# A change to a kernel

A Trainium2 kernel in raw Bass. Each change is traced through the code before it is run; then its result is given, and at the end why.

## The inputs

From the reference program:

~~~python
kernel_name = 'mk_seq_postln_d1_jaxref_r4_5794e5'
~~~

The reference program's inputs, by name, type and shape:

~~~text
L0_attn_x: float32 [16, 512, 256]
L0_attn_w_in: float32 [768, 256]
L0_attn_w_out: float32 [256, 256]
L0_ffn_wf: float32 [256, 256]
L0_ffn_uf: float32 [256, 256]
L0_ffn_bf: float32 [256]
L0_ffn_wi: float32 [256, 256]
L0_ffn_ui: float32 [256, 256]
L0_ffn_bi: float32 [256]
L0_ffn_wc: float32 [256, 256]
L0_ffn_uc: float32 [256, 256]
L0_ffn_bc: float32 [256]
L0_ffn_wo: float32 [256, 256]
L0_ffn_uo: float32 [256, 256]
L0_ffn_bo: float32 [256]
L0_ffn_in_c: float32 [256]
~~~

## The kernel

This version passes the check below. Parts that the changes do not touch are left out, as marked.

~~~python
import numpy as np
import concourse.bass as bass
from concourse import mybir
from contextlib import ExitStack
B, S, E = 16, 512, 256
H = 16
D = E // H
WIN = 128
NB = S // WIN
KC = E // 128
QUADS = H // 4
EPS = 1e-5
MASKED = -1e30
ROWS_Q = ((0, 0, 2), (2 * D, 0, 1))
ROWS_K = ((0, 0, 1), (D, 0, 2))
ROW_TILE = 3 * D
N_TILES = 8
ROW_BIAS = ROW_TILE + N_TILES
SLOPE_PARTS = 3
ROW_MAX = ROW_BIAS + SLOPE_PARTS
K_MAXIMA = ROW_MAX
K_SCORES = ROW_MAX + 1
PITCH = D + 1
VCOLS = H * PITCH + 16
SLOTS = 16
SC_LAG = 7
STACK_DMAS = 8
MAXROW_DMAS = 2
def build(nc, x, xt, w_in, w_out, w_gates, u_gates, b_gates, w_o, u_o, b_o, in_c, q_rows, k_rows, q_slopes, out):
    F32, F32R, BF16 = mybir.dt.float32, mybir.dt.float32r, mybir.dt.bfloat16
    ACT, ALU, AX = mybir.ActivationFunctionType, mybir.AluOpType, mybir.AxisListType
    ctx = ExitStack()
    with ctx:
        def sb(name, shape, dt=F32):
            return ctx.enter_context(nc.sbuf_tensor(name, shape, dt))
        def sem(name):
            return ctx.enter_context(nc.semaphore(name))
# ... lines 38 to 51 left out
        max_rows = sb("max_rows", [16, 128], F32R)
        ctx_raw = sb("ctx_raw", [128, S])
        rden = sb("rden", [128, 16])
        o_tok = sb("o_tok", [128, NB, E])
        oT = sb("oT", [128, 2, KC, S], F32R)
        x_res = sb("x_res", [128, NB, E])
        y = sb("y", [128, NB, E])
        stats = sb("stats", [128, NB, 6])
        mean_var = sb("mean_var", [128, 2, NB, 2])
        var_eps = sb("var_eps", [128, NB])
        rstd = sb("rstd", [128, 2, NB])
        shift = sb("shift", [128, 2, NB])
        minus_mean = sb("minus_mean", [128, NB])
        x1T = sb("x1T", [128, 2, KC, S], F32R)
        gate = sb("gate", [128, 4, S])
        c2 = sb("c2", [128, KC, S])
        cT = sb("cT", [128, 2, KC, S], F32R)
        bias_raw = sb("bias_raw", [128, 3, KC])
        bias_half = sb("bias_half", [128, 2, KC])
        inc_sb = sb("inc_sb", [128, KC])
        bo_sb = sb("bo_sb", [128, E])
        minus_half = sb("minus_half", [128, NB])
        slope_sb = sb("slope_sb", [128, H // 2])
        ident = sb("ident", [128, 128])
        ident_r = sb("ident_r", [128, 128], F32R)
        mask = sb("mask", [128, 2 * WIN])
        banks = [ctx.enter_context(nc.psum_tensor(f"bank{i}", [128, S], F32)) for i in range(8)]
        MX, SC = banks[0:2], banks[2:4]
        PAIRS = banks[4:6], banks[6:8]
        q_rows_raw = Pt[:, 4, 0:S]
        k_rows_raw = Pt[:, 5, 0:S]
        cu = qk_parts[:, 0, :, :, :].rearrange("p a b s -> p a (b s)").rearrange("p a (n e) -> p a n e", n=NB)
        x_hidden = gate[:, 0:3, :]
        parts2 = (x1T, oT)
        ring = (y[:, :, :], xt_raw[:, :, :].rearrange("p a b -> p (a b)").rearrange("p (n e) -> p n e", n=NB),
                o_tok[:, :, :], x_res[:, :, :])
        z_ring = [Pt[:, i, :].rearrange("p (n e) -> p n e", n=NB) for i in range(4)]
        h_ring = [c2[:, :, :], gate[:, 0:2, :]]
        x1_dram = nc.dram_tensor("x1_dram", [B, S, E], F32).ap()
        parts_dram = nc.dram_tensor("parts_dram", [2, 2, 2, H // 2, 2, D, S], F32).ap()
        tok = "(n p) e -> p n e"
        win_in, weights_in, small_in, rows_in = [sem(f"win_in{n}") for n in range(3)], sem("weights_in"), sem("small_in"), sem("rows_in")
        xt_in, xres_in, x1_out, x1_in = sem("xt_in"), sem("xres_in"), sem("x1_out"), [sem(f"x1_in{i}") for i in range(4)]
        parts_out = [[sem(f"{which}_parts_out{c}") for which in ("q", "k")] for c in range(2)]
        stacked = [sem(f"stacked{g}") for g in range(QUADS)]
        maxrow = [sem(f"maxrow{g}") for g in range(QUADS)]
        q_rows_done, k_rows_done, win_hi, win_lo, w_halved = sem("q_rows_done"), sem("k_rows_done"), sem("win_hi"), sem("win_lo"), sem("w_halved")
        out_sem = [sem(f"out{i}") for i in range(4)]
        const_ready, const_step, v_ones, w_hi, w_lo, c_init = (
            sem(n) for n in ("const_ready", "const_step", "v_ones", "w_hi", "w_lo", "c_init"))
        c0_set, c0_hi, c0_lo = sem("c0_set"), sem("c0_hi"), sem("c0_lo")
        first_rows, first_key_rows = sem("first_rows"), sem("first_key_rows")
        waits_passed = sem("waits_passed")
        bias_ready = sem("bias_ready")
        mx_ready, sc_ready, mt_ready, pv_ready, ct_ready, v_ready, qk_ready, ot_ready, op_ready, xt_ready, f_ready = (
            sem(n) for n in ("mx_ready", "sc_ready", "mt_ready", "pv_ready", "ct_ready", "v_ready", "qk_ready",
                             "ot_ready", "op_ready", "xt_ready", "f_ready"))
        exp_done, ctx_done, maxrow_done, v_done, qkhi_done, othi_done, x1hi_done, gate_done, chi_done, xhi_done = (
            sem(n) for n in ("exp_done", "ctx_done", "maxrow_done", "v_done", "qkhi_done", "othi_done", "x1hi_done",
                             "gate_done", "chi_done", "xhi_done"))
        red_done, rden_done, o_done, qklo_done, otlo_done, y_done, stat_done, mv_done, x1_done = (
            sem(n) for n in ("red_done", "rden_done", "o_done", "qklo_done", "otlo_done", "y_done",
                             "stat_done", "mv_done", "x1_done"))
        x1lo_done, kept_done, taken_done, c_done, clo_done, xlo_done = (
            sem(n) for n in ("x1lo_done", "kept_done", "taken_done", "c_done", "clo_done", "xlo_done"))
        masked_done, vareps_done, rstd_done, shift_done = sem("masked_done"), sem("vareps_done"), sem("rstd_done"), sem("shift_done")
        half_ready = sem("half_ready")
        wo_done = sem("wo_done")
        cu_ready, cu_sum, cuhi_done, culo_done = sem("cu_ready"), sem("cu_sum"), sem("cuhi_done"), sem("culo_done")
        t2_ready, t2hi, t2lo, o2_ready, h_done, z_done, st2, mv2, ve2, rs2, sh2, fin2 = (
            sem(n) for n in ("t2_ready", "t2hi", "t2lo", "o2_ready", "h_done", "z_done", "st2", "mv2", "ve2", "rs2", "sh2", "fin2"))
        block = ctx.enter_context(nc.Block())
        w_stage = Pt[:, 0:4, :].rearrange("p a b -> p (a b)")
        win_stage = w_stage[:, 0:1536].rearrange("p (c n) -> p c n", c=KC)
        STAGED = ((Wout, w_stage[:, 1536:2048]), (Wg, w_stage[:, 2048:3584]),
                  (Wo, w_stage[:, 3584:4096]), (Ug, gate[:, 0:3, :].rearrange("p a b -> p (a b)")), (Uo, ctx_raw[:, :]))
        def real(t):
            return 0 <= t < B
        def wait(eng, s, per, t, k):
            if t < 0:
                return
            k, t = (per, B - 1) if t >= B else (k, t)
            if per * t + k > 0:
                eng.wait_ge(s, per * t + k)
        FIRST_DMAS = 24
        def refilled(eng, t, g):
            if g:
                wait(eng, stacked[g], 16 * STACK_DMAS, t, 16 * STACK_DMAS)
            elif t == 0:
                eng.wait_ge(first_rows, 16 * FIRST_DMAS)
            elif t > 0:
                eng.wait_ge(stacked[0], 16 * STACK_DMAS * t)
        def first_refill(queue, which, part, row):
            dst = (Qs, Ks)[which]
            for head in range(4):
                r = 64 * (head % 2) + row
                queue.dma_start(dst[r:r + D, head // 2, :].bitcast(F32),
                                qk_parts[D * head:D * head + D, 0, which, part, :].bitcast(F32)).then_inc(first_rows, 16)
        def first_parts(queue, which):
            for part in range(2):
                queue.dma_start(parts_dram[0, 0, which, 4:8, part, :, :],
                                qk_parts[64:128, 0, which, part, :].bitcast(F32)).then_inc(parts_out[0][which], 16)
        def before(t, g):
            return (t, g - 1) if g else (t - 1, QUADS - 1)
        def scored_at(t, slot):
            u = SLOTS * t + slot - SC_LAG
            return u // SLOTS, u % SLOTS // 4, u % 4
        def freed(eng, *users):
            for s, per, t, k in users:
                if real(t):
                    wait(eng, s, per, t, k)
                    return
        T2 = MX, SC
        LAST_GATES = (*PAIRS[1], *MX, *SC)
        ORDER = (B - 1, *range(B - 1))
        def pairs_of(t):
            return PAIRS[t % 2], PAIRS[1 - t % 2]
        def pair_half(s):
            return s // 2, s % 2
        def probabilities(g, hh):
            return Pt[:, 4 * (g % 2) + hh, :]
        def steps(eng, step, last=B):
            for t in range(B):
                step(t, t // 4, t % 4)
        @block.sync
        def _(sp):
            v = "(c p) n -> p c n"
            sp.dma_start(xt_raw[:, :, :], xt[0].rearrange("(c p) s -> p c s", p=128)).then_inc(xt_in, 16)
            sp.dma_start(q_rows_raw, q_rows).then_inc(rows_in, 16)
            sp.dma_start(k_rows_raw, k_rows).then_inc(rows_in, 16)
            sp.dma_start(slope_sb[:, :], q_slopes).then_inc(rows_in, 16)
            for n in range(1, 3):
                sp.dma_start(win_stage[:, :, E * n:E * n + E], w_in.rearrange(v, p=128)[:, :, E * n:E * n + E]).then_inc(win_in[n], 16)
            sp.dma_start(bias_raw[:, :, :], b_gates).then_inc(small_in, 16)
            sp.dma_start(inc_sb[:, :], in_c).then_inc(small_in, 16)
# ... lines 187 to 193 left out
            def parts_to_dram(t, c):
                for g in (2 * c, 2 * c + 1):
                    refilled(sp, t - 2, g)
                for which in range(2):
                    wait(sp, qklo_done, 4, t, 2 * c + which + 1)
                    for part in range(2):
                        sp.dma_start(parts_dram[t % 2, c, which, :, part, :, :],
                                     qk_parts[:, c, which, part, :].bitcast(F32)).then_inc(parts_out[c][which], 16)
            def stack(t, g):
                c, b = g // 2, 2 * (g % 2)
                wait(sp, sc_ready, 32, t - 1, 8 * g + 8)
                if t == 0:
                    sp.wait_ge(q_rows_done, 2 * g + 2)
                    sp.wait_ge(k_rows_done, g)
                for which, (dst, groups) in enumerate(((Qs, ROWS_Q), (Ks, ROWS_K))):
                    wait(sp, parts_out[c][which], 32, t, 32)
                    src = parts_dram[t % 2, c, which].rearrange("(b o) l d s -> o (l d) b s", o=2)
                    for odd in range(2):
                        for r, part, n in groups:
                            sp.dma_start(dst[64 * odd + r:64 * odd + r + n * D, 2 * g:2 * g + 2, :].bitcast(F32),
                                         src[odd, part * D:(part + n) * D, b:b + 2, :]).then_inc(stacked[g], 16)
            def max_to_stack(t, g):
                wait(sp, maxrow_done, 4, t, g + 1)
                for odd in range(2):
                    r = 64 * odd + ROW_MAX
                    sp.dma_start(Qs[r:r + 1, 2 * g:2 * g + 2, :].bitcast(F32),
                                 max_rows[8 * odd:8 * odd + 8, :].bitcast(F32)).then_inc(maxrow[g], 16)
            def load_xt(t):
                wait(sp, xlo_done, 2, t - 1, 2)
                sp.dma_start(xt_raw[:, :, :], xt[t].rearrange("(c p) s -> p c s", p=128)).then_inc(xt_in, 16)
            def iteration(t):
                p1, p2, n1, now = real(t - 1), real(t - 2), real(t + 1), real(t)
                if p1: max_to_stack(t - 1, 3)
                if t > 0 and now: stack(t, 1)
                if p2:
                    wait(sp, y_done, 2, t - 3, 2)
                    sp.dma_start(x_res[:, :, :], x[t - 2].rearrange(tok, p=128)).then_inc(xres_in, 16)
                if real(t + 2): load_xt(t + 2)
                if now:
                    stack(t, 2)
                    max_to_stack(t, 0)
                    stack(t, 3)
                if n1: parts_to_dram(t + 1, 0)
                if now: max_to_stack(t, 1)
                if p2 and t - 2 < B - 1:
                    wait(sp, x1_done, 4, t - 2, 4)
                    sp.dma_start(x1_dram[t - 2].rearrange(tok, p=128), y[:, :, :]).then_inc(x1_out, 16)
                if n1: stack(t + 1, 0)
                if now: max_to_stack(t, 2)
                if n1: parts_to_dram(t + 1, 1)
            load_xt(1)
            sp.wait_ge(q_rows_done, 2)
            sp.wait_ge(qkhi_done, 1)
            first_refill(sp, 0, 0, 0)
            first_refill(sp, 0, 0, 2 * D)
            sp.wait_ge(qklo_done, 1)
            first_refill(sp, 0, 1, D)
            sp.wait_ge(first_key_rows, 1)
            sp.wait_ge(qklo_done, 2)
            first_refill(sp, 1, 1, 2 * D)
            first_parts(sp, 0)
            stack(0, 1)
            parts_to_dram(0, 1)
            for t in range(B + 2):
                iteration(t)
            def load(u, i):
                sp.dma_start(ring[i], x1_dram[ORDER[u]].rearrange(tok, p=128)).then_inc(x1_in[i], 16)
            def move(u, rnd, i):
                if u + 4 < B:
                    sp.wait_ge(z_done, u + 1)
                    load(u + 4, i)
                if u > 0:
                    store(u - 1)
            def store(u):
                sp.wait_ge(fin2, 4 * u + 4)
                sp.dma_start(out[ORDER[u]].rearrange(tok, p=128), z_ring[u % 4]).then_inc(out_sem[u % 4], 16)
            sp.wait_ge(x1_out, 16 * (B - 1))
            sp.wait_ge(xlo_done, 2 * B)
            load(1, 1)
            sp.wait_ge(ot_ready, 2 * B)
            load(2, 2)
            sp.wait_ge(y_done, 2 * B)
            load(3, 3)
            steps(sp, move, B - 4)
            store(B - 1)
            for i in range(4):
                sp.wait_ge(out_sem[i], 16 * B // 4)
        @block.gpsimd
        def _(pool):
            gp = nc.gpsimd
            gp.memset(ident[:, :], 0.0).then_inc(const_step, 1)
            gp.memset(mask[:, :], 0.0).then_inc(const_step, 1)
            gp.memset(minus_half[:, :], -0.5).then_inc(const_step, 1)
            pool.wait_ge(const_step, 3)
            gp.affine_select(out=ident[:, :], in_=ident[:, :], compare_op=ALU.not_equal, fill=1.0, base=0,
                             pattern=[[-1, 128]], channel_multiplier=1).then_inc(const_step, 1)
            own, prev = mask[:, WIN:2 * WIN], mask[:, 0:WIN]
            gp.affine_select(out=own, in_=own, compare_op=ALU.is_ge, fill=MASKED, base=0,
                             pattern=[[-1, WIN]], channel_multiplier=1).then_inc(const_ready, 1)
            gp.affine_select(out=prev, in_=prev, compare_op=ALU.is_ge, fill=MASKED, base=0,
                             pattern=[[1, WIN]], channel_multiplier=-1).then_inc(const_ready, 1)
            pool.wait_ge(const_step, 4)
            gp.tensor_copy(ident_r[:, :], ident[:, :]).then_inc(const_ready, 1)
            gp.memset(Vp[:, :, :], 1.0).then_inc(v_ones, 1)
            pool.wait_ge(rows_in, 48)
            pool.wait_ge(win_lo, 3)
            for g in range(1, QUADS):
                gp.tensor_copy(Ks[:, 2 * g:2 * g + 2, :], k_rows_raw.unsqueeze(1).to_broadcast([128, 2, S])).then_inc(k_rows_done, 1)
            for n, (dst, src) in enumerate(STAGED):
                pool.wait_ge(w_hi, n + 1)
                gp.tensor_tensor(dst[:, 1, :, :].rearrange("p a b -> p (a b)"), src,
                                 dst[:, 0, :, :].rearrange("p a b -> p (a b)").bitcast(F32), ALU.subtract).then_inc(w_lo, 1)
            for j in range(KC):
                pool.wait_ge(c0_hi, j + 1)
                gp.tensor_tensor(cT[:, 1, j, :], c2[:, j, :], cT[:, 0, j, :].bitcast(F32), ALU.subtract).then_inc(c0_lo, 1)
            def window(t, g, hh):
                p4 = probabilities(g, hh).rearrange("p (j c) -> p j c", c=256)
                wait(pool, exp_done, 32, t, 8 * g + 4 * (hh // 2) + 3 + hh % 2)
                gp.affine_select(out=p4[:, :, 0:128], in_=p4[:, :, 0:128], compare_op=ALU.is_ge, fill=0.0, base=0,
                                 pattern=[[0, 4], [1, 128]], channel_multiplier=-1)
                gp.affine_select(out=p4[:, 0:3, 128:256], in_=p4[:, 0:3, 128:256], compare_op=ALU.is_ge, fill=0.0, base=0,
                                 pattern=[[0, 3], [-1, 128]], channel_multiplier=1).then_inc(masked_done, 1)
            def inverse_std(t):
                wait(pool, mv_done, 4, t, 4)
                gp.tensor_scalar(var_eps[:, :], mean_var[:, 0, :, 1], EPS, None, ALU.add).then_inc(vareps_done, 1)
                wait(pool, vareps_done, 1, t, 1)
                wait(pool, x1_done, 4, t - 1, 4)
                gp.tensor_scalar(minus_mean[:, :], mean_var[:, 0, :, 0], -1.0, None, ALU.mult).then_inc(rstd_done, 1)
                gp.tensor_tensor(rstd[:, 0, :], var_eps[:, :], minus_half[:, :], ALU.pow).then_inc(rstd_done, 1)
                wait(pool, rstd_done, 2, t, 2)
                gp.tensor_tensor(shift[:, 0, :], minus_mean[:, :], rstd[:, 0, :], ALU.mult).then_inc(shift_done, 1)
            def c_lo(t, j):
                wait(pool, chi_done, 2, t, j + 1)
                gp.tensor_tensor(cT[:, 1, j, :], c2[:, j, :], cT[:, 0, j, :].bitcast(F32), ALU.subtract).then_inc(clo_done, 1)
            def iteration(t):
                p1, p2, now = real(t - 1), real(t - 2), real(t)
                if p1:
                    for hh in range(4):
                        window(t - 1, 2, hh)
                    if t == B: inverse_std(t - 2)
                    for hh in range(2):
                        window(t - 1, 3, hh)
# ... lines 336 to 351 left out
            def second(t, rnd, i):
                if t >= 2:
                    pool.wait_ge(fin2, 4 * t - 4)
                pool.wait_ge(mv2, 4 * t + 4)
                if t >= 1:
                    pool.wait_ge(sh2, t)
                gp.tensor_scalar(var_eps[:, :], mean_var[:, i % 2, :, 1], EPS, None, ALU.add).then_inc(ve2, 1)
                gp.tensor_scalar(minus_mean[:, :], mean_var[:, i % 2, :, 0], -1.0, None, ALU.mult).then_inc(ve2, 1)
                pool.wait_ge(ve2, 2 * t + 2)
                gp.tensor_tensor(rstd[:, i % 2, :], var_eps[:, :], minus_half[:, :], ALU.pow).then_inc(rs2, 1)
                pool.wait_ge(rs2, t + 1)
                gp.tensor_tensor(shift[:, i % 2, :], minus_mean[:, :], rstd[:, i % 2, :], ALU.mult).then_inc(sh2, 1)
            steps(pool, second)
        @block.scalar
        def _(act):
            sc = nc.scalar
            def weights_hi(n):
                dst, src = STAGED[n]
                if n >= 3:
                    sc.activation(src, src, ACT.Copy, scale=0.5).then_inc(w_halved, 1)
                    act.wait_ge(w_halved, n - 2)
                sc.activation(dst[:, 0, :, :].rearrange("p a b -> p (a b)"), src, ACT.Copy).then_inc(w_hi, 1)
            def win_hi_part(n):
                act.wait_ge(win_in[n], 16)
                sc.activation(Win[:, 0, :, E * n:E * n + E], win_stage[:, :, E * n:E * n + E], ACT.Copy).then_inc(win_hi, 1)
            def x_hi(t, c):
                if c == 0:
                    wait(act, xt_in, 16, t, 16)
                    wait(act, v_ready, 2, t - 2, 2)
                sc.activation(xT[:, t % 2, 0, c, :], xt_raw[:, c, :], ACT.Copy).then_inc(xhi_done, 1)
            def qk_hi(t, k, bank):
                wait(act, parts_out[k // 2][k % 2], 32, t - 1, 32)
                wait(act, qk_ready, 4, t, k + 1)
                sc.activation(qk_parts[:, k // 2, k % 2, 0, :], bank[:, :], ACT.Copy,
                              scale=float(D) ** -0.5 if k % 2 == 0 else 1.0).then_inc(qkhi_done, 1)
            def v_out(t, half, bank):
                if half == 0:
                    wait(act, pv_ready, 4, t - 1, 4)
                wait(act, v_ready, 2, t, half + 1)
                sc.activation(Vp[:, 2 * half:2 * half + 2, 0:H * PITCH].rearrange("p n (h d) -> p n h d", d=PITCH)[:, :, :, 0:D],
                              bank[:, :].rearrange("p (n h d) -> p n h d", n=2, h=H), ACT.Copy).then_inc(v_done, 1)
            def exps(t, g, s):
                pair, a = pair_half(s)
                n = S - WIN * a
                if s == 0:
                    wait(act, pv_ready, 4, t, g - 1)
                for odd in range(2):
                    wait(act, sc_ready, 32, t, 8 * g + 2 * s + odd + 1)
                    sc.activation(probabilities(g, 2 * pair + odd)[:, S * a:S * a + n], SC[odd][:, 0:n], ACT.Exp).then_inc(exp_done, 1)
            def max_row(t, g, bank):
                pt, pg = before(t, g)
                wait(act, maxrow[pg], 16 * MAXROW_DMAS, pt, 16 * MAXROW_DMAS)
                wait(act, mt_ready, 4, t, g + 1)
                sc.activation(max_rows[:, :], bank[0:16, 0:128], ACT.Copy, scale=-1.0).then_inc(maxrow_done, 1)
            def ctx_out(t, g, bank):
                wait(act, pv_ready, 4, t, g + 1)
                wait(act, ct_ready, 4, t, g)
                sc.activation(ctx_raw[:, :], bank[:, :], ACT.Copy).then_inc(ctx_done, 1)
            def ot_hi(t, c, bank):
                if c == 0:
                    wait(act, op_ready, 2, t - 1, 2)
                wait(act, ot_ready, 2, t, c + 1)
                sc.activation(oT[:, 0, c, :], bank[:, :], ACT.Copy).then_inc(othi_done, 1)
            def layernorm(t):
                wait(act, shift_done, 1, t, 1)
                for n in range(NB):
                    sc.activation(y[:, n, :], y[:, n, :], ACT.Identity, bias=shift[:, 0, n:n + 1],
                                  scale=rstd[:, 0, n:n + 1]).then_inc(x1_done, 1)
            def x1_hi(t, c, bank):
                if c == 0:
                    wait(act, f_ready, 6, t - 1, 6)
                wait(act, xt_ready, 2, t, c + 1)
                sc.activation(x1T[:, 0, c, :], bank[:, :], ACT.Copy).then_inc(x1hi_done, 1)
            def gates(t, k, bank):
                j, which = k // 3, k % 3
                wait(act, c_done, 2, t, 1 if k > 3 else 0)
                wait(act, f_ready, 6, t, k + 1)
                bank = LAST_GATES[k] if t == B - 1 else bank
                if which < 2:
                    ins = sc.activation(gate[:, k if k == 3 else which, :], bank[:, :], ACT.Tanh, bias=bias_half[:, which, j:j + 1], scale=0.5)
                else:
                    ins = sc.activation(gate[:, which, :], bank[:, :], ACT.Tanh, bias=bias_raw[:, which, j:j + 1])
                ins.then_inc(gate_done, 1)
            def c_hi(t, j):
                wait(act, f_ready, 6, t, 6)
                wait(act, c_done, 2, t, j + 1)
                sc.activation(cT[:, 0, j, :], c2[:, j, :], ACT.Copy).then_inc(chi_done, 1)
# ... lines 439 to 441 left out
                def attend(slot):
                    st, g, s = scored_at(t, slot)
                    if (st, g, s) == (0, 0, 0): act.wait_ge(w_lo, 5)
                    if real(st): exps(st, g, s)
# ... lines 446 to 495 left out
            def hi2(u):
                if u == 1:
                    act.wait_ge(op_ready, 2 * B)
                else:
                    act.wait_ge(wo_done, u - 1)
                for c in range(KC):
                    act.wait_ge(t2_ready, 2 * (u - 1) + c + 1)
                    sc.activation(parts2[u % 2][:, 0, c, :], T2[u % 2][c][:, :], ACT.Copy).then_inc(t2hi, 1)
# ... lines 504 to 528 left out
                c_hi(t - 2, 1)
                ctx_out(t, 3, MX[1])
                gates(t - 1, 0, A0)
                gates(t - 1, 1, A1)
                gates(t - 1, 2, B0)
                gates(t - 1, 3, B1)
                ot_hi(t, 0, MX[0])
                ot_hi(t, 1, MX[1])
                gates(t - 1, 4, A0)
                gates(t - 1, 5, A1)
                c_hi(t - 1, 0)
                c_hi(t - 1, 1)
                hi2(1)
                layernorm(t)
                x1_hi(t, 0, A0)
                x1_hi(t, 1, A1)
                for k in range(6):
                    gates(t, k, None)
                for j in range(KC):
                    c_hi(t, j)
            sc.dma_start(win_stage[:, :, 0:E], w_in.rearrange("(c p) n -> p c n", p=128)[:, :, 0:E]).then_inc(win_in[0], 16)
            for c in range(KC):
                x_hi(0, c)
            for n in range(3):
                win_hi_part(n)
            act.wait_ge(rows_in, 48)
            sc.activation(Ks[:, 0:2, :], k_rows_raw.unsqueeze(1).to_broadcast([128, 2, S]), ACT.Copy).then_inc(first_key_rows, 1)
            qk_hi(0, 0, banks[6])
            qk_hi(0, 1, banks[7])
            act.wait_ge(first_key_rows, 1)
            act.wait_ge(qkhi_done, 2)
            first_refill(sc, 1, 0, 0)
            qk_hi(0, 2, banks[4])
            first_refill(sc, 1, 0, D)
            qk_hi(0, 3, banks[5])
            act.wait_ge(qklo_done, 2)
            first_parts(sc, 1)
            act.wait_ge(weights_in, 80)
            for n in range(5):
                weights_hi(n)
            act.wait_ge(bias_ready, 1)
            act.wait_ge(c_init, 1)
            act.wait_ge(small_in, 48)
            for j in range(KC):
                sc.activation(c2[:, j, :], c2[:, j, :], ACT.Copy, scale=inc_sb[:, j:j + 1]).then_inc(c0_set, 1)
            for j in range(KC):
                act.wait_ge(c0_set, j + 1)
                sc.activation(cT[:, 0, j, :], c2[:, j, :], ACT.Copy).then_inc(c0_hi, 1)
            act.wait_ge(v_ones, 1)
            for t in range(B):
                iteration(t)
            last_sequences()
            def hidden(t, rnd, i):
                if 2 < t + 1 < B:
                    hi2(t + 1)
                if t >= 3:
                    layernorm2(t - 2, i - 2)
                if t >= 2:
                    act.wait_ge(z_done, t - 1)
                for a in range(2):
                    act.wait_ge(o2_ready, 2 * t + (a + 1))
                    sc.activation(h_ring[i % 2][:, a, :], banks[4 + 2 * (i % 2) + a][:, :], ACT.Tanh).then_inc(h_done, 1)
                if t == 2:
                    layernorm2(t - 2, i - 2)
            def layernorm2(t, i):
                act.wait_ge(sh2, t + 1)
                z = z_ring[i % 4]
                for n in range(NB):
                    sc.activation(z[:, n, :], z[:, n, :], ACT.Identity, bias=shift[:, i % 2, n:n + 1],
                                  scale=rstd[:, i % 2, n:n + 1]).then_inc(fin2, 1)
            hi2(2)
            for a in range(2):
                act.wait_ge(cu_sum, a + 1)
                sc.activation(cu[:, 0, 2 * a:2 * a + 2, :], x_hidden[:, a, :].rearrange("p (n e) -> p n e", n=2), ACT.Copy).then_inc(cuhi_done, 1)
            steps(act, hidden)
            layernorm2(B - 2, B - 2)
            layernorm2(B - 1, B - 1)
        @block.vector
        def _(dve):
            ve = nc.vector
            def minus_hi(out_, in_, hi, scale=1.0):
                return ve.scalar_tensor_tensor(out_, in_, scale, hi.bitcast(F32), op0=ALU.mult, op1=ALU.subtract)
            def win_lo_part(n):
                dve.wait_ge(win_hi, n + 1)
                minus_hi(Win[:, 1, :, E * n:E * n + E], win_stage[:, :, E * n:E * n + E], Win[:, 0, :, E * n:E * n + E]).then_inc(win_lo, 1)
            def query_rows(pair):
                ve.tensor_scalar(Qs[:, pair, :], q_rows_raw, slope_sb[:, pair:pair + 1], None, ALU.add).then_inc(q_rows_done, 1)
            def x_lo(t, c):
                wait(dve, xhi_done, 2, t, c + 1)
                minus_hi(xT[:, t % 2, 1, c, :], xt_raw[:, c, :], xT[:, t % 2, 0, c, :]).then_inc(xlo_done, 1)
            def qk_lo(t, k, bank):
                wait(dve, qkhi_done, 4, t, k + 1)
                minus_hi(qk_parts[:, k // 2, k % 2, 1, :], bank[:, :], qk_parts[:, k // 2, k % 2, 0, :],
                         float(D) ** -0.5 if k % 2 == 0 else 1.0).then_inc(qklo_done, 1)
            def maxima(t, g, s):
                pair, a = pair_half(s)
                if s == 0:
                    wait(dve, mt_ready, 4, t, g - 1)
                for odd in range(2):
                    wait(dve, mx_ready, 32, t, 8 * g + 2 * s + odd + 1)
                    for n in (2 * a, 2 * a + 1):
                        at, keys = 8 * odd + 4 * pair + n, slice(0 if n else WIN, 2 * WIN)
                        raw = MX[odd][:, 256 * (n % 2):256 * (n % 2) + 256][:, keys]
                        ins = ve.tensor_tensor_reduce(out=raw, in0=raw, in1=mask[:, keys], scale=1.0, scalar=MASKED,
                                                      op0=ALU.add, op1=ALU.max, accum_out=max_q[:, g % 2, at:at + 1])
                    ins.then_inc(red_done, 1)
            def normalise(t, g, bank):
                c4 = bank[:, :].rearrange("p (n h d) -> p n h d", n=NB, h=4)
                wait(dve, ct_ready, 4, t, g + 1)
                wait(dve, o_done, 4, t, g)
                ve.reciprocal(rden[:, :].rearrange("p (n h) -> p n h", n=NB), c4[:, :, :, D]).then_inc(rden_done, 1)
                wait(dve, rden_done, 4, t, g + 1)
                wait(dve, ot_ready, 2, t - 1, 2)
                o4 = o_tok[:, :, 4 * D * g:4 * D * (g + 1)].rearrange("p n (h d) -> p n h d", h=4)
                r4 = rden[:, :].rearrange("p (n h) -> p n h", n=NB).unsqueeze(3).to_broadcast([128, NB, 4, D])
                ve.tensor_tensor(o4, c4[:, :, :, 0:D], r4, ALU.mult).then_inc(o_done, 1)
            def ot_lo(t, c, bank):
                wait(dve, othi_done, 2, t, c + 1)
                minus_hi(oT[:, 1, c, :], bank[:, :], oT[:, 0, c, :]).then_inc(otlo_done, 1)
            def residual(t, half, bank):
                if half == 0:
                    wait(dve, xres_in, 16, t, 16)
                    wait(dve, xt_ready, 2, t - 1, 2)
                    wait(dve, x1_out, 16, t - 1, 16)
                wait(dve, op_ready, 2, t, half + 1)
                ve.tensor_tensor(y[:, 2 * half:2 * half + 2, :], bank[:, :].rearrange("p (n e) -> p n e", n=2),
                                 x_res[:, 2 * half:2 * half + 2, :], ALU.add).then_inc(y_done, 1)
            def statistics(t, half):
                for n in (2 * half, 2 * half + 1):
                    wait(dve, y_done, 2, t, half + 1)
                    ve.bn_stats(stats[:, n, :], y[:, n, :]).then_inc(stat_done, 1)
            def moments(t):
                for n in range(NB):
                    wait(dve, stat_done, 4, t, n + 1)
                    ve.bn_aggr(mean_var[:, 0, n, :], stats[:, n, :]).then_inc(mv_done, 1)
            def x1_lo(t, c, bank):
                wait(dve, x1hi_done, 2, t, c + 1)
                minus_hi(x1T[:, 1, c, :], bank[:, :], x1T[:, 0, c, :]).then_inc(x1lo_done, 1)
            def forget(t, j):
                wait(dve, gate_done, 6, t, 3 * j + 1)
                wait(dve, c_done, 2, t - 1, j + 1)
                ve.scalar_tensor_tensor(gate[:, 3 * j, :], gate[:, 3 * j, :], 1.0, c2[:, j, :], op0=ALU.add, op1=ALU.mult).then_inc(kept_done, 1)
            def take_in(t, j):
                wait(dve, gate_done, 6, t, 3 * j + 3)
                ve.scalar_tensor_tensor(gate[:, 1, :], gate[:, 1, :], 1.0, gate[:, 2, :], op0=ALU.add, op1=ALU.mult).then_inc(taken_done, 1)
                wait(dve, kept_done, 2, t, j + 1)
                wait(dve, taken_done, 2, t, j + 1)
                wait(dve, chi_done, 2, t - 1, j + 1)
                wait(dve, clo_done, 2, t - 1, j + 1)
                ve.scalar_tensor_tensor(c2[:, j, :], gate[:, 3 * j, :], 0.5, gate[:, 1, :], op0=ALU.mult, op1=ALU.add).then_inc(c_done, 1)
            def update(t, j):
                forget(t, j)
                take_in(t, j)
            def c_lo(t, j):
                wait(dve, chi_done, 2, t, j + 1)
                minus_hi(cT[:, 1, j, :], c2[:, j, :], cT[:, 0, j, :]).then_inc(clo_done, 1)
# ... lines 685 to 687 left out
                def attend(slot):
                    maxima(t, slot // 4, slot % 4)
# ... lines 690 to 734 left out
            def lo2(u):
                for c in range(KC):
                    dve.wait_ge(t2hi, 2 * (u - 1) + c + 1)
                    minus_hi(parts2[u % 2][:, 1, c, :], T2[u % 2][c][:, :], parts2[u % 2][:, 0, c, :]).then_inc(t2lo, 1)
            def last_sequences():
# ... lines 740 to 755 left out
                c_lo(t - 2, 0)
                c_lo(t - 2, 1)
                normalise(t, 3, MX[0])
                update(t - 1, 0)
                ot_lo(t, 0, MX[0])
                ot_lo(t, 1, MX[1])
                update(t - 1, 1)
                c_lo(t - 1, 0)
                c_lo(t - 1, 1)
                residual(t, 0, MX[0])
                residual(t, 1, MX[1])
                statistics(t, 0)
                statistics(t, 1)
                moments(t)
                lo2(1)
                x1_lo(t, 0, A0)
                x1_lo(t, 1, A1)
                update(t, 0)
                update(t, 1)
                for j in range(KC):
                    c_lo(t, j)
            ve.memset(c2[:, :, :], 2.0).then_inc(c_init, 1)
            for c in range(KC):
                x_lo(0, c)
            for n in range(3):
                win_lo_part(n)
            dve.wait_ge(rows_in, 48)
            for pair in range(2):
                query_rows(pair)
            qk_lo(0, 0, banks[6])
            qk_lo(0, 1, banks[7])
            for pair in range(2, H // 2):
                query_rows(pair)
            qk_lo(0, 2, banks[4])
            qk_lo(0, 3, banks[5])
            dve.wait_ge(small_in, 48)
            ve.tensor_scalar(bias_half[:, :, :], bias_raw[:, 0:2, :], 0.5, None, ALU.mult).then_inc(bias_ready, 1)
            for t in range(B):
                iteration(t)
            last_sequences()
            def finish(t, rnd, i):
                if t == 1:
                    lo2(3)
                elif 3 < t + 1 < B:
                    lo2(t + 1)
                if t >= 4:
                    dve.wait_ge(out_sem[i], 16 * rnd)
                dve.wait_ge(h_done, 2 * t + 2)
                ve.tensor_tensor(z_ring[i], h_ring[i % 2].rearrange("p a (n e) -> p (a n) e", e=E), ring[i], ALU.add).then_inc(z_done, 1)
                dve.wait_ge(z_done, t + 1)
                for n in range(NB):
                    ve.bn_stats(stats[:, n, :], z_ring[i][:, n, :]).then_inc(st2, 1)
                if t >= 2:
                    dve.wait_ge(sh2, t - 1)
                for n in range(NB):
                    dve.wait_ge(st2, 4 * t + (n + 1))
                    ve.bn_aggr(mean_var[:, i % 2, n, :], stats[:, n, :]).then_inc(mv2, 1)
            lo2(2)
            for a in range(2):
                dve.wait_ge(cu_ready, a + 1)
                ve.tensor_tensor(x_hidden[:, a, :].rearrange("p (n e) -> p n e", n=2), SC[a][:, :].rearrange("p (n e) -> p n e", n=2),
                                 bo_sb[:, :].unsqueeze(1).to_broadcast([128, 2, E]), ALU.add).then_inc(cu_sum, 1)
            for a in range(2):
                dve.wait_ge(cuhi_done, a + 1)
                minus_hi(cu[:, 1, 2 * a:2 * a + 2, :], x_hidden[:, a, :].rearrange("p (n e) -> p n e", n=2),
                         cu[:, 0, 2 * a:2 * a + 2, :]).then_inc(culo_done, 1)
            steps(dve, finish)
        @block.tensor
        def _(pe):
            te = nc.tensor
            PASSES = ((0, 0), (0, 1), (1, 0))
            LOW, HIGH = slice(0, 64), slice(64, 128)
            halves = [0]
            def product(out_, pairs, s, first=True, last=True):
                todo = [(w(a), m(b)) for w, m in pairs for a, b in PASSES]
                for n, (w, m) in enumerate(todo):
                    ins = te.matmul(out_, w, m, start=(first and n == 0), stop=(last and n == len(todo) - 1))
                if s is not None:
                    ins.then_inc(s, 1)
            def abreast(p, q, turn, s, opens=True):
                rows = (LOW, HIGH) if turn == 0 else (HIGH, LOW)
                if turn == 1:
                    pe.wait_ge(half_ready, halves[0])
                for n in range(len(p)):
                    for (out_, w, m), r in zip((p[n], q[n]), rows):
                        final = turn == 1 and n == len(p) - 1
                        ins = te.matmul(out_, w(r), m(r), start=(turn == 0 and opens and n == 0), stop=final, skip_group_check=True)
                        if final:
                            ins.then_inc(s, 1)
                if turn == 0:
                    halves[0] += 1
                    ins.then_inc(half_ready, 1)
            def raw_scores(t, g, s):
                pair, a = pair_half(s)
                if s == 0:
                    refilled(pe, t, g)
                for n in (2 * a, 2 * a + 1):
                    keys = slice(0 if n else WIN, 2 * WIN)
                    for odd in range(2):
                        if n == 2 * a:
                            wait(pe, red_done, 32, t, 8 * g + 2 * s + odd - 1)
                        rows = slice(64 * odd, 64 * odd + K_MAXIMA)
                        first = (n - 1) * WIN + keys.start
                        ins = te.matmul(MX[odd][:, 256 * (n % 2):256 * (n % 2) + 256][:, keys],
                                        Qs[rows, 2 * g + pair, n * WIN:(n + 1) * WIN], Ks[rows, 2 * g + pair, first:(n + 1) * WIN],
                                        start=True, stop=True)
                        if n % 2:
                            ins.then_inc(mx_ready, 1)
            def max_transpose(t, g, bank):
                wait(pe, red_done, 32, t, 8 * g + 8)
                te.matmul(bank[0:16, 0:128], max_q[:, g % 2, :], ident[:, :], start=True, stop=True).then_inc(mt_ready, 1)
            def scores(t, g, s):
                pair, a = pair_half(s)
                if s == 0:
                    wait(pe, maxrow[g], 16 * MAXROW_DMAS, t, 16 * MAXROW_DMAS)
                for j in (2 * a, 2 * a + 1):
                    width = min(2 * WIN, S - j * WIN)
                    for odd in range(2):
                        if j == 2 * a:
                            wait(pe, exp_done, 32, t, 8 * g + 2 * s + odd - 1)
                        rows = slice(64 * odd, 64 * odd + K_SCORES)
                        ins = te.matmul(SC[odd][:, 256 * (j % 2):256 * (j % 2) + width], Ks[rows, 2 * g + pair, j * WIN:(j + 1) * WIN],
                                        Qs[rows, 2 * g + pair, j * WIN:j * WIN + width], start=True, stop=True)
                        if j % 2:
                            ins.then_inc(sc_ready, 1)
            def values(t, g, bank):
                wait(pe, masked_done, 16, t, 4 * g + 4)
                if g == 0:
                    wait(pe, v_done, 2, t, 2)
                for j in range(NB):
                    width = min(2 * WIN, S - j * WIN)
                    for hh in range(4):
                        h = 4 * g + hh
                        ins = te.matmul(bank[32 * hh:32 * hh + 32, j * WIN:j * WIN + width], Vp[:, j, PITCH * h:PITCH * h + 32],
                                        probabilities(g, hh)[:, 256 * j:256 * j + width], start=(j == 0), stop=(j == NB - 1),
                                        skip_group_check=True)
                ins.then_inc(pv_ready, 1)
            def ctx_transpose(t, g, bank):
                wait(pe, ctx_done, 4, t, g + 1)
                for n in range(NB):
                    ins = te.transpose(bank[:, WIN * n:WIN * (n + 1)], ctx_raw[:, WIN * n:WIN * (n + 1)], ident[:, :])
                ins.then_inc(ct_ready, 1)
            def qk_halves(t, k, bank):
                col = 128 * k
                return [(bank[:, :], lambda r, a=a, c=c: Win[r, a, c, col:col + 128], lambda r, b=b, c=c: xT[r, t % 2, b, c, :])
                        for c in range(KC) for a, b in PASSES]
            def v_halves(t, half, bank):
                return [(bank[:, E * (n % 2):E * (n % 2) + E], lambda r, a=a, c=c, n=n: xT[r, t % 2, a, c, n * WIN:(n + 1) * WIN],
                         lambda r, b=b, c=c: Win[r, b, c, 2 * E:3 * E])
                        for n in (2 * half, 2 * half + 1) for c in range(KC) for a, b in PASSES]
            def out_halves(half, bank):
                return [(bank[:, E * (n % 2):E * (n % 2) + E], lambda r, a=a, c=c, n=n: oT[r, a, c, n * WIN:(n + 1) * WIN],
                         lambda r, b=b, c=c: Wout[r, b, c, :])
                        for n in (2 * half, 2 * half + 1) for c in range(KC) for a, b in PASSES]
            def gate_halves(k, bank, state_first=False):
                col = E * (k % 3) + 128 * (k // 3)
                x_part, state_part = ([(bank[:, :], lambda r, a=a, c=c, w=w: w[r, a, c, col:col + 128], lambda r, b=b, c=c, m=m: m[r, b, c, :])
                                       for c in range(KC) for a, b in PASSES] for w, m in ((Wg, x1T), (Ug, cT)))
                return state_part + x_part if state_first else x_part + state_part
            def project_qk(t, k, bank):
                wait(pe, xlo_done, 2, t, 2)
                col = 128 * k
                product(bank[:, :], [(lambda a, c=c: Win[:, a, c, col:col + 128], lambda b, c=c: xT[:, t % 2, b, c, :])
                                     for c in range(KC)], qk_ready)
            def o_transpose(t, c, bank):
                wait(pe, o_done, 4, t, 4)
                for n in range(NB):
                    ins = te.transpose(bank[:, WIN * n:WIN * (n + 1)], o_tok[:, n, 128 * c:128 * c + 128], ident[:, :])
                ins.then_inc(ot_ready, 1)
            def project_out(t, half, bank):
                wait(pe, otlo_done, 2, t, 2)
                for n in (2 * half, 2 * half + 1):
                    product(bank[:, E * (n % 2):E * (n % 2) + E],
                            [(lambda a, c=c: oT[:, a, c, n * WIN:(n + 1) * WIN], lambda b, c=c: Wout[:, b, c, :])
                             for c in range(KC)], op_ready if n % 2 else None)
            def x1_transpose(t, c, bank):
                wait(pe, x1_done, 4, t, 4)
                for n in range(NB):
                    ins = te.transpose(bank[:, WIN * n:WIN * (n + 1)], y[:, n, 128 * c:128 * c + 128], ident[:, :])
                ins.then_inc(xt_ready, 1)
            def gate_pairs(k, weight, operand):
                col = E * (k % 3) + 128 * (k // 3)
                return [(lambda a, c=c: weight[:, a, c, col:col + 128], lambda b, c=c: operand[:, b, c, :]) for c in range(KC)]
            def gate_of_input(t, k, bank):
                wait(pe, x1lo_done, 2, t, 2)
                product(bank[:, :], gate_pairs(k, Wg, x1T), None, last=False)
            def gate_of_state(t, k, bank):
                wait(pe, clo_done, 2, t - 1, 2)
                product(bank[:, :], gate_pairs(k, Ug, cT), f_ready, first=False)
            def last_gates_of_state(some):
                t = B - 1
                pe.wait_ge(clo_done, 2 * t)
                pe.wait_ge(gate_done, 6 * t)
                for k in some:
                    if k == 2:
                        pe.wait_ge(y_done, 2 * B)
                    if k == 4:
                        pe.wait_ge(t2lo, 2)
                    product(LAST_GATES[k][:, :], gate_pairs(k, Ug, cT), None, last=False)
            def last_gates_of_input():
                t = B - 1
                wait(pe, x1lo_done, 2, t, 2)
                for bank, k in zip(LAST_GATES, range(6)):
                    product(bank[:, :], gate_pairs(k, Wg, x1T), f_ready, first=False)
# ... lines 960 to 962 left out
                def attend(slot):
                    raw_scores(t, slot // 4, slot % 4)
                    st, g, s = scored_at(t, slot)
                    if real(st):
                        scores(st, g, s)
# ... lines 968 to 1062 left out
            def transpose2(u):
                pe.wait_ge(x1_in[u % 4], 16 * ((u + 3) // 4))
                if u == 2:
                    pe.wait_ge(gate_done, 6 * (B - 1) + 4)
                elif u >= 3:
                    pe.wait_ge(t2lo, 2 * (u - 2))
                if u == 3:
                    pe.wait_ge(cu_sum, 2)
                for c in range(KC):
                    for n in range(NB):
                        ins = te.transpose(T2[u % 2][c][:, WIN * n:WIN * (n + 1)], ring[u % 4][:, n, 128 * c:128 * c + 128], ident[:, :])
                    ins.then_inc(t2_ready, 1)
# ... lines 1075 to 1077 left out
                def gate_both(u, k, bank):
                    gate_of_input(u, k, bank)
                    gate_of_state(u, k, bank)
# ... lines 1081 to 1155 left out
            def product_wo(u):
# ... lines 1157 to 1162 left out
                for n in range(NB):
                    for c in range(KC):
                        for wa, wb in PASSES:
                            ins = te.matmul(banks[4 + 2 * (u % 2) + n // 2][:, E * (n % 2):E * (n % 2) + E],
                                            parts2[u % 2][:, wa, c, n * WIN:(n + 1) * WIN], Wo[:, wb, c, :],
                                            start=(n % 2 == 0 and c == 0 and (wa, wb) == PASSES[0]), stop=False, skip_group_check=True)
                ins.then_inc(wo_done, 1)
            def add_cu(u):
                for a in range(2):
                    if u == 0:
                        pe.wait_ge(culo_done, a + 1)
                    for part in range(2):
                        ins = te.matmul(banks[4 + 2 * (u % 2) + a][:, :], ident_r[:, :],
                                        cu[:, part, 2 * a:2 * a + 2, :].rearrange("p n e -> p (n e)"),
                                        start=False, stop=(part == 1), skip_group_check=True)
                    ins.then_inc(o2_ready, 1)
# ... lines 1179 to 1182 left out
            for n in range(NB):
                product(SC[n // 2][:, E * (n % 2):E * (n % 2) + E],
                        [(lambda a, c=c: cT[:, a, c, n * WIN:(n + 1) * WIN], lambda b, c=c: Uo[:, b, c, :])
                         for c in range(KC)], cu_ready if n % 2 else None)
            product_wo(1)
            add_cu(0)
# ... lines 1189 to 1194 left out
def kernel(L0_attn_x, L0_attn_w_in, L0_attn_w_out, L0_ffn_wf, L0_ffn_uf, L0_ffn_bf, L0_ffn_wi, L0_ffn_ui, L0_ffn_bi,
# ... lines 1196 to 1198 left out
    def rows(a):
        return np.ascontiguousarray(a)
# ... lines 1201 to 1235 left out
    args = [nc.dram_tensor(f"in_{n}", a.shape, mybir.dt.from_np(a.dtype), kind="ExternalInput").ap() for n, a in arrays.items()]
    result = nc.dram_tensor("result", (B, S, E), mybir.dt.float32, kind="ExternalOutput").ap()
# ... lines 1238 to 1241 left out
~~~

## The check

Each version is built for the chip and then run in the instruction-level simulator with its race detector on. The run must end, and the outputs must be finite and agree with the reference within bounds. A version can fail by a data race, a semaphore race, a deadlock, NaN or inf, wrong values, a read of memory that it has not written, or a refusal by the build. The simulator fills memory that was never written with NaN and refuses most reads of bytes that still belong to an earlier tile.

## Change 1, to the kernel above

~~~diff
--- before.py
+++ after.py
@@ -116,7 +116,7 @@
             sem(n) for n in ("x1lo_done", "kept_done", "taken_done", "c_done", "clo_done", "xlo_done"))
         masked_done, vareps_done, rstd_done, shift_done = sem("masked_done"), sem("vareps_done"), sem("rstd_done"), sem("shift_done")
         half_ready = sem("half_ready")
-        wo_done = sem("wo_done")
+        wo_done, fin_last = sem("wo_done"), sem("fin_last")
         cu_ready, cu_sum, cuhi_done, culo_done = sem("cu_ready"), sem("cu_sum"), sem("cuhi_done"), sem("culo_done")
         t2_ready, t2hi, t2lo, o2_ready, h_done, z_done, st2, mv2, ve2, rs2, sh2, fin2 = (
             sem(n) for n in ("t2_ready", "t2hi", "t2lo", "o2_ready", "h_done", "z_done", "st2", "mv2", "ve2", "rs2", "sh2", "fin2"))
@@ -265,7 +265,9 @@
                 if u > 0:
                     store(u - 1)
             def store(u):
-                sp.wait_ge(fin2, 4 * u + 4)
+                if u == B - 1:
+                    sp.wait_ge(fin_last, 2)
+                sp.wait_ge(fin2, 4 * u + (4 if u < B - 1 else 2))
                 sp.dma_start(out[ORDER[u]].rearrange(tok, p=128), z_ring[u % 4]).then_inc(out_sem[u % 4], 16)
             sp.wait_ge(x1_out, 16 * (B - 1))
             sp.wait_ge(xlo_done, 2 * B)
@@ -593,7 +595,7 @@
             def layernorm2(t, i):
                 act.wait_ge(sh2, t + 1)
                 z = z_ring[i % 4]
-                for n in range(NB):
+                for n in range(NB if t < B - 1 else NB // 2):
                     sc.activation(z[:, n, :], z[:, n, :], ACT.Identity, bias=shift[:, i % 2, n:n + 1],
                                   scale=rstd[:, i % 2, n:n + 1]).then_inc(fin2, 1)
             hi2(2)
@@ -820,6 +822,11 @@
                 minus_hi(cu[:, 1, 2 * a:2 * a + 2, :], x_hidden[:, a, :].rearrange("p (n e) -> p n e", n=2),
                          cu[:, 0, 2 * a:2 * a + 2, :]).then_inc(culo_done, 1)
             steps(dve, finish)
+            last = (B - 1) % 2
+            dve.wait_ge(sh2, B)
+            for n in range(NB // 2, NB):
+                z = z_ring[(B - 1) % 4][:, n, :]
+                ve.tensor_scalar(z, z, rstd[:, last, n:n + 1], shift[:, last, n:n + 1], ALU.mult, ALU.add).then_inc(fin_last, 1)
         @block.tensor
         def _(pe):
             te = nc.tensor
~~~

### Trace

1. Hunks in order.
 - Names: `wo_done, fin_last = sem("wo_done"), sem("fin_last")` adds one semaphore.
 - `store(u)` on SP: for u = B-1 it waits for `fin_last` at 2, then for `fin2` at 4u + 2 instead of 4u + 4. The DMA out of `z_ring[u % 4]` is unchanged.
 - `layernorm2(t, i)` on ScalarE: the loop over n runs 0..3 for t < 15 and 0..1 for t = 15.
 - VectorE after `steps(dve, finish)`: it waits for `sh2` at 16, then runs two in-place `tensor_scalar` on `z_ring[3][:, 2..3, :]` with `rstd[:, 1, n]` and `shift[:, 1, n]`, each adding 1 to `fin_last`.

2. Semaphore budget. The printed lists, in order, give 6 input semaphores, 7 for `xt_in` to `x1_in`, 4 `parts_out`, 8 `stacked` and `maxrow`, 5, 4 `out`, 6, 3, 2, 1, 1, 11, 10, 9, 6, 4, 1, 1, 4, 12. The sum is 105, and the new one makes 106. The Trainium skill's overview gives 256 per NeuronCore. The left-out lines 38 to 51 lie among the buffer declarations, and one more name is far from the limit. The tuple assignment has two names and two values.

3. Does `fin2` still reach every value waited for? ScalarE's calls of `layernorm2`: `hidden(2)` calls it with t = 0 after its tanh operations; `hidden(3)` calls it with 1; `hidden(9)` with 7; `hidden(15)` with 13. The calls for 14 and 15 follow `steps`. Sequences 0 to 14 each add 4, total 60. Sequence 15 adds 2, total 62.
 Waits: `store(0)` 4, `store(7)` 32, `store(14)` 4·14 + 4 = 60, `store(15)` 4·15 + 2 = 62. Pool's `second` waits for 4t - 4, at most 56 for t = 15. No printed wait asks for 64. The precedence inside `4 * u + (4 if u < B - 1 else 2)` is held by its brackets.

4. Which store calls take the new branch? `steps(sp, move, B - 4)` ignores its third argument and runs t = 0..15. `move(u)` stores u - 1, so 0..14. Then `store(B - 1)` runs once and takes `fin_last` >= 2. VectorE adds exactly 2. All increments of `fin_last` come from VectorE and all of `fin2` from ScalarE, each in its own queue order, and both final waits ask for the full total. A value that a different mixture of increments could reach does not arise.

5. Can the new wait close a cycle? VectorE waits for `sh2` at 16. Pool adds one per `second(t)`, t = 0..15, so 16 in all. `second(15)` needs `fin2` >= 56 (sequences 0..13, all on ScalarE inside `steps`), `mv2` >= 64 and `sh2` >= 15. `mv2` reaches 64 at the end of VectorE's own `finish(15)`, which is issued before the new wait. `fin2` at 56 comes from `layernorm2(13)`, called in `hidden(15)` before its wait for `z_done` at 14; it needs `sh2` >= 14. None of these depends on `fin_last`. SP reaches `store(15)` after `store(14)`, whose 60 comes from ScalarE's `layernorm2(14)` with `sh2` >= 15. VectorE's `out_sem` waits sit inside `finish`, before the new code; for t = 15 it asks for `out_sem[3]` at 48, which are stores 3, 7 and 11. `store(11)` is issued in `move(12)`, whose `z_done` wait is skipped since 12 + 4 < 16 is false. No loop forms.

6. Are the indices the same as ScalarE would have used? ScalarE is called with i = B - 1 = 15: `z_ring[15 % 4]` is 3 and `shift[:, 15 % 2, ...]` is half 1. VectorE uses `(B - 1) % 4` = 3 and `last` = 1. Pool's `second(15)` has i = 3 and writes `rstd[:, 1, :]` and `shift[:, 1, :]`. `finish(15)` wrote `z_ring[3]` and `mean_var[:, 1, n, :]`. All agree.

7. Ordering of the scalar operands. `sh2` is raised by the instruction writing `shift`. The write of `rstd` raises `rs2`, and Pool waits `rs2` >= t + 1 before issuing the shift, so `sh2` = 16 carries both. Could Pool overwrite half 1 while VectorE reads? `second(15)` is the last call; nothing later writes it in the printed lines.

8. Ordering of the z bytes on VectorE. The Vector page of the Trainium skill warns that same-engine read-after-write is not safe without a semaphore. The z write raises `z_done` and `finish(15)` waits for `z_done` >= 16 before `bn_stats`, so the write has landed. The in-place write also follows reads by four `bn_stats`: each raises `st2`, `bn_aggr` waits up to 4·15 + 4 = 64, and Pool waited for `mv2` >= 64 before it led to `sh2` = 16. Those reads are finished. The two new instructions touch n = 2 and n = 3, which are 256 elements apart and do not overlap.

9. ScalarE against VectorE on `z_ring[3]`: n = 0, 1 cover elements 0..511 of `Pt[:, 3, :]`; n = 2, 3 cover 512..1023. They are disjoint. ScalarE's concurrent `layernorm2(14)` is on `z_ring[2]` with half 0. The earlier store of `z_ring[3]`, u = 11, finished before `finish(15)` wrote, by `out_sem[3]` >= 48.

10. Does the final DMA read all four quarters after their writes? The first two are ordered by `fin2` at 62, the last two by `fin_last` at 2. With 62, not 60, ScalarE's two final writes are included. The final `out_sem` waits, 64 each, count four stores per slot and are unaffected.

11. Legality. `tensor_scalar(out, in, scalar1, scalar2, op0, op1)` keeps the positional order of `query_rows`, with the second slot filled. Both scalars are [128, 1] slices of F32 tensors declared by `sb` with its default, so they share a dtype as the page on scalar operands asks. Everything is in SBUF and starts at partition 0. The output is exactly the input range, not a shifted overlap, so a two-port mode writes each element only where it was itself read. The dtype of `Pt` is on a left-out line, but z is sent to the F32 output without a bitcast, as F32 would be.

12. Value. ScalarE computes z·rstd + shift. VectorE computes mult by `rstd`, then add `shift`, in fp32, with shift = -mean·rstd. A rounding difference is the most it can give. The names `z` and `last` are local to the vector block and hide nothing printed there.

13. Weighing. The left-out parts, among them `iteration`, `last_sequences` and `product_wo`, are not changed. The riskiest new access is VectorE's in-place write of `z_ring[3][:, 2:4, :]` with `rstd` from Pool; `dve.wait_ge(sh2, B)` closes it, and `sp.wait_ge(fin_last, 2)` closes the store after it. No fault is found, and the forecast is that the version passes.

Verdict before the run: it passes the check (chance of passing: 96 in 100).

### Result

The version passed the check.

## Why change 1 passed

A near version failed with a semaphore race:

~~~text
SemaphoreRace: DVE (I-8541) increments semaphore 204:fin2 from 60 to 61 and is not ordered after SP (I-1370)'s wait for it >= 60, which can be met by Activation (I-5190) (incremented it to 57), Activation (I-5191) (incremented it to 58), Activation (I-5192) (incremented it to 59), Activation (I-5193) (incremented it to 60) and also by Activation (I-5190) (incremented it to 57), Activation (I-5191) (incremented it to 58), Activation (I-5192) (incremented it to 59) and this update: on hardware the wait may pass after either.
~~~

From that version to this one:

~~~diff
--- before.py
+++ after.py
@@ -117,5 +117,5 @@
         masked_done, vareps_done, rstd_done, shift_done = sem("masked_done"), sem("vareps_done"), sem("rstd_done"), sem("shift_done")
         half_ready = sem("half_ready")
-        wo_done = sem("wo_done")
+        wo_done, fin_last = sem("wo_done"), sem("fin_last")
         cu_ready, cu_sum, cuhi_done, culo_done = sem("cu_ready"), sem("cu_sum"), sem("cuhi_done"), sem("culo_done")
         t2_ready, t2hi, t2lo, o2_ready, h_done, z_done, st2, mv2, ve2, rs2, sh2, fin2 = (
@@ -266,5 +266,7 @@
                     store(u - 1)
             def store(u):
-                sp.wait_ge(fin2, 4 * u + 4)
+                if u == B - 1:
+                    sp.wait_ge(fin_last, 2)
+                sp.wait_ge(fin2, 4 * u + (4 if u < B - 1 else 2))
                 sp.dma_start(out[ORDER[u]].rearrange(tok, p=128), z_ring[u % 4]).then_inc(out_sem[u % 4], 16)
             sp.wait_ge(x1_out, 16 * (B - 1))
@@ -825,5 +827,5 @@
             for n in range(NB // 2, NB):
                 z = z_ring[(B - 1) % 4][:, n, :]
-                ve.tensor_scalar(z, z, rstd[:, last, n:n + 1], shift[:, last, n:n + 1], ALU.mult, ALU.add).then_inc(fin2, 1)
+                ve.tensor_scalar(z, z, rstd[:, last, n:n + 1], shift[:, last, n:n + 1], ALU.mult, ALU.add).then_inc(fin_last, 1)
         @block.tensor
         def _(pe):
~~~

The fragile place is the count behind `store(14)`. Sequence 14 is normalised by ScalarE's `layernorm2(B - 2, B - 2)`, which takes `fin2` from 56 to 60. VectorE's tail waits only for `dve.wait_ge(sh2, B)`. That needs `fin2` at 56 through Pool's `second(15)`, but nothing of `layernorm2(14)`, so VectorE can run beside it.

In the near version the tail ended in `.then_inc(fin2, 1)`. The message shows the outcome: SP's wait for 60 can be met by Activation's four increments, or by three of them and VectorE's. In the second case `store(14)` could copy `z_ring[2]` before its last quarter is normalised.

Here the tail ends in `.then_inc(fin_last, 1)`, so only ScalarE raises `fin2`, and 60 again means that its first 60 updates are complete. `store(15)` needs both `sp.wait_ge(fin_last, 2)` and `fin2` at 4·15 + 2 = 62, which are the full totals of the two counters.

The deciding rule, from the message, is that a wait must not be reachable by increments of another engine that it does not count and that are ordered neither after it nor after the increments that it counts. The z bytes are ordered by `z_done`, `st2`, `mv2` and `sh2`.

On a chip. No chip run of this version is shown, and a pass in the simulator leaves that open.

The trace in hindsight. The forecast was right. Step 4 decided it: `fin_last` is raised only by VectorE and `fin2` only by ScalarE, so no other mixture can meet a wait. Step 3 supplied the values, 60 for `store(14)` and 62 for `store(15)`, and both recount correctly, as does the total of 106 semaphores. Step 4 did not say which earlier wait a shared counter would have endangered; the near version shows it was the one at 60. Step 11 inferred the dtype of `Pt` from its use, and step 2 assumed that the left-out declarations do not bring the semaphores near the limit; the pass settles that the build accepts both.

To carry over. When part of a loop moves to a second engine, check whether its increments on the old semaphore could meet an earlier wait meant for the first engine's work. If nothing orders them after that wait or after the increments that it counts, look for a separate counter, and recount the totals of both.
